# A change to a kernel

A Trainium2 kernel in raw Bass. Each change is traced through the code before it is run; then its result is given, and at the end why.

## The inputs

From the reference program:

~~~python
kernel_name = 'mk_xattn_seq_d2_seqx_r4_b6f3cc'
~~~

The reference program's inputs, by name, type and shape:

~~~text
x: float32 [8, 512, 256]
ctx_1024: float32 [8, 1601, 256]
mask_SxS_fc0: float32 [512, 512]
L0_xattn_wq: float32 [256, 256]
L0_xattn_wk: float32 [256, 256]
L0_xattn_wv: float32 [256, 256]
L0_xattn_wo: float32 [256, 256]
L0_xattn_bo: float32 [256]
L0_xattn_gq: float32 [256]
L0_xattn_gkv: float32 [256]
L1_xattn_attn_ln_w: float32 [256]
L1_xattn_attn_ln_b: float32 [256]
L1_xattn_q_w: float32 [256, 256]
L1_xattn_q_b: float32 [256]
L1_xattn_k_w: float32 [256, 256]
L1_xattn_v_w: float32 [256, 256]
L1_xattn_v_b: float32 [256]
L1_xattn_o_w: float32 [256, 256]
L1_xattn_o_b: float32 [256]
L1_xattn_cross_ln_w: float32 [256]
L1_xattn_cross_ln_b: float32 [256]
L1_xattn_cq_w: float32 [256, 256]
L1_xattn_cq_b: float32 [256]
L1_xattn_ck_w: float32 [256, 256]
L1_xattn_cv_w: float32 [256, 256]
L1_xattn_cv_b: float32 [256]
L1_xattn_co_w: float32 [256, 256]
L1_xattn_co_b: float32 [256]
L1_xattn_mlp_ln_w: float32 [256]
L1_xattn_mlp_ln_b: float32 [256]
L1_xattn_fc1_w: float32 [1024, 256]
L1_xattn_fc1_b: float32 [1024]
L1_xattn_fc2_w: float32 [256, 1024]
L1_xattn_fc2_b: float32 [256]
~~~

## The kernel

This version passes the check below. Parts that the changes do not touch are left out, as marked.

~~~python
from contextlib import ExitStack
import concourse.bass as bass
import concourse.mybir as mybir
P = 128
B, S, D = 8, 512, 256
H, DH = 16, 16
KV = 1601
F = 1024
GH = 4
NG = H // GH
GW = GH * DH
VH = DH + 1
DC = D // P
FC = F // P
NQT = S // P
KVT = -(-KV // P)
SCALE = DH ** -0.5
EPS_RMS, EPS_LN = 1e-6, 1e-5
K_PARTS = [0, 0, 0, 1, 1, 2]
Q_PARTS = [0, 1, 2, 0, 1, 0]
PR = DH * len(K_PARTS)
MR = 3
MAX_ROWS = GH * (S // P)
SB = 3
MB = 3
NP = 2
MASK_DVE = 2
NCP = 4
FLAT = GH * NG * KV
ROW_NAMES = ["L0_xattn_gq", "L0_xattn_bo", "L1_xattn_v_b", "L1_xattn_o_b",
             "L1_xattn_cv_b", "L1_xattn_co_b", "L1_xattn_fc2_b"]
COL_NAMES = ["L0_xattn_gq", "L0_xattn_gkv", "L1_xattn_attn_ln_w", "L1_xattn_attn_ln_b",
             "L1_xattn_cross_ln_w", "L1_xattn_cross_ln_b", "L1_xattn_mlp_ln_w", "L1_xattn_mlp_ln_b",
             "L1_xattn_q_b", "L1_xattn_cq_b", "L1_xattn_fc1_b"]
LOWEST = -3.4028234e38
MASK_FLOOR = -3.0e38
BF16_ONES = 1.0019379
F32 = mybir.dt.float32
BF16 = mybir.dt.bfloat16
ALU = mybir.AluOpType
ACT = mybir.ActivationFunctionType
AX = mybir.AxisListType
class Count:
    def __init__(self, sems, unit=1, start=1):
        self.sems, self.unit = sems, unit
        self.base, self.per = {}, {}
        self.total = [start] * len(sems)
    def plan(self, stage, uses, times=B):
        n = len(self.sems)
        self.base[stage] = list(self.total)
        self.per[stage] = [len(range(s, uses, n)) for s in range(n)]
        self.total = [t + times * p for t, p in zip(self.total, self.per[stage])]
    def sem(self, k):
        return self.sems[k % len(self.sems)]
    def before(self, stage, b, k):
        s = k % len(self.sems)
        fixed = (self.base[stage][s] + k // len(self.sems)) * self.unit
        return self.sems[s], b * (self.per[stage][s] * self.unit) + fixed
    def done(self, stage, b, k):
        sem, value = self.before(stage, b, k)
        return sem, value + self.unit
class Stage:
    def __init__(self, name, index, keys, masked):
        self.name, self.index, self.keys, self.masked = name, index, keys, masked
        self.KT = -(-keys // P)
        self.steps = NG * self.KT
        self.NCH = -(-keys // 512)
        width = -(-keys // self.NCH)
        self.chunks = [(c * width, min(width, keys - c * width)) for c in range(self.NCH)]
        self.rows = [min(P, keys - t * P) for t in range(self.KT)]
        self.max_uses = MAX_ROWS * self.NCH
        self.lead = 3 if self.KT > 4 else 2
        self.tail = ["turn3", "oT0", "oT1", "out0", "out1", "hT0", "hT1"]
        self.tail += {"L0": ["q0", "q1", "k0", "k1", "v0", "v1"], "self": ["q0", "q1"], "cross": []}[name]
L0, SELF, CROSS = Stage("L0", 0, KV, False), Stage("self", 1, S, True), Stage("cross", 2, KV, False)
STAGES = (L0, SELF, CROSS)
class Body:
    def __init__(self, st, kind, r=0):
        self.st, self.kind, self.r = st, kind, r
        self.b = {"first": 0, "mid": r + 1, "last": B - 1, "end": B}[kind]
        self.name = f"{st.name} {kind}"
        if kind == "first":
            self.tail_st, self.tail_b = (STAGES[st.index - 1], B - 1) if st.index else (None, None)
        else:
            self.tail_st = st
            self.tail_b = {"mid": r, "last": B - 2, "end": B - 1}[kind]
        self.small = [[] for _ in range(st.steps)]
        if kind != "end":
            for g in range(NG):
                if g:
                    self.small[g * st.KT + 1].append(("turn", g - 1))
                if self.following(g + 1):
                    self.small[(g + 1) * st.KT - st.lead].append(("max", g + 1))
        if self.tail_st is not None:
            items = self.tail_st.tail
            if kind == "end":
                at = [0] * len(items)
            elif st.KT > 4:
                at = [n for n in range(1, st.steps) if n % 3 == 1 and not self.small[n]]
            else:
                at = [1, 2, 3, 4, 5, 8, 9, 10, 11, 12, 13, 14, 15]
            for n, item in zip(at, items):
                self.small[n].append(("tail", item))
        self.order = [x for step in self.small for x in step]
    def following(self, k):
        if k < NG:
            return self.st, self.b, k
        if self.kind != "last":
            return self.st, self.b + 1, k - NG
        if self.st.index + 1 < len(STAGES):
            return STAGES[self.st.index + 1], 0, k - NG
        return None
    def share(self, i):
        if self.kind == "end":
            return None, []
        ahead = self.st.lead - 1
        g, t = divmod(i + ahead, self.st.KT)
        to = self.following(g + 1)
        if not to or (self.kind == "last" and g == NG):
            return None, []
        slots = self.st.KT - 1
        if self.kind == "first" and g == 0:
            t, slots = t - ahead, slots - ahead
        n = to[0].max_uses
        return to, [c for c in range(n) if c * slots // n == t]
    def step_of(self, item):
        for i, step in enumerate(self.small):
            if item in step:
                return i
        return None
def build(nc, a, out):
    ctx = ExitStack()
    with ctx:
        def sb(name, shape, dt=F32):
            return ctx.enter_context(nc.sbuf_tensor(name, shape, dt))
        counts = []
        def sems(name, n=1, unit=1):
            counts.append(Count([ctx.enter_context(nc.semaphore(f"{name}{i}" if n > 1 else name)) for i in range(n)], unit))
            return counts[-1]
        def sem(name):
            return ctx.enter_context(nc.semaphore(name))
        def dram(name, shape, dt=F32):
            return nc.dram_tensor(name, shape, dt).ap()
        k_dram = [dram(f"k_parts_{s.name}", (B, 3, D, s.keys), BF16) for s in STAGES]
        q_dram = [dram(f"q_parts_{s.name}", (B, 3, D, S), BF16) for s in STAGES]
        v_dram = [dram(f"v_{s.name}", (B, NG, P, s.KT * GH * VH)) for s in STAGES]
        x_dram = [dram(f"x_{i}", (B, S, D)) for i in range(4)]
        h_dram = dram("h_mlp", (B, P, DC * S))
        keys_flat = sb("keys_flat", [P, FLAT], BF16)
        keys = keys_flat[:, :].rearrange("p (g j t) -> p g j t", g=NG, j=GH)
        queries = sb("queries", [P, NG, GH, S], BF16)
        values = sb("values", [P, NG, KVT, GH, VH])
        probs = sb("probs", [P, NP, GH * S])
        v_stage = sb("v_stage", [P, NG, KVT, GH, VH])
        w_names = ["L0_xattn_wq", "L0_xattn_wk", "L0_xattn_wv", "L0_xattn_wo",
                   "L1_xattn_q_w", "L1_xattn_k_w", "L1_xattn_v_w", "L1_xattn_o_w",
                   "L1_xattn_cq_w", "L1_xattn_ck_w", "L1_xattn_cv_w", "L1_xattn_co_w"]
        weights = sb("weights", [P, len(w_names), DC, D])
        w = {n: weights[:, i] for i, n in enumerate(w_names)}
        mask_q = sb("mask_q", [P, NQT, S])
# ... lines 161 to 170 left out
        parts = sb("parts", [P, 2, 3, S], BF16)
        rows = sb("rows", [P, len(ROW_NAMES), D])
        row = {n: rows[:, i] for i, n in enumerate(ROW_NAMES)}
        cols = sb("cols", [P, len(COL_NAMES), DC])
        col = {n: cols[:, i] for i, n in enumerate(COL_NAMES[:-1])}
        fc1_b = sb("fc1_b", [P, FC])
# ... lines 177 to 180 left out
        NTT = KVT + NQT
# ... lines 182 to 184 left out
        rstd = sb("rstd", [P, NTT])
        part_max = sb("part_max", [P, GH * NQT * 4])
        neg_max = sb("neg_max", [P, GH * NQT])
        max_parts = sb("max_parts", [P, MR * GH * NQT], BF16)
        max_rows = sb("max_rows", [MR * GH * NQT, P], BF16)
        recip = sb("recip", [P, NQT, GH])
        f32_flat = keys_flat[:, :].bitcast(F32)
        c_tok = f32_flat[:, 0:KVT * D].rearrange("p (t d) -> p t d", t=KVT)
        at = KVT * D
        c_raw = f32_flat[:, at:at + DC * KV].rearrange("p (c t) -> p c t", c=DC)
        at += DC * KV
        c_norm = f32_flat[:, at:at + DC * KV].rearrange("p (c t) -> p c t", c=DC)
        c_proj = probs[:, 0].rearrange("p (i t) -> p i t", i=NCP)
        c_parts = queries[:, 0:3].rearrange("p a g t -> p (a g t)").rearrange("p (i k t) -> p i k t", i=NCP, k=3)
# ... lines 199 to 202 left out
        psum = ctx.enter_context(nc.psum_tensor("psum", [P, 8, 512], F32))
# ... lines 204 to 206 left out
        small = psum[:, 7]
        def tok(dr, b):
            return dr[bass.ds(b, 1)].rearrange("b (t p) d -> p (b t) d", p=P)
        def staged(t, r=P):
            return v_stage[0:r, :, t, :, 0:DH]
        def by_head(ap):
            return ap.rearrange("p (g j d) -> p g j d", g=NG, j=GH)
# ... lines 214 to 241 left out
        N_LOADS = len(K_PARTS) + len(Q_PARTS) + 1
# ... lines 243 to 246 left out
        masked_done = sems("masked", SB)
# ... lines 248 to 275 left out
            def _(sp):
                for c in counts:
                    for one in c.sems:
                        sp.sem_inc(one, c.unit)
        def settle(eng, name):
            eng.sem_inc(waited[name], 1)
# ... lines 282 to 306 left out
        A = "context"
# ... lines 308 to 313 left out
        for kind, _, _ in plan:
# ... lines 315 to 323 left out
        with nc.Block() as block:
            @block.sync
            def _(sp):
                def load_tokens(b):
                    full = (KVT - 1) * P
                    src = a["ctx"][bass.ds(b, 1), 0:full, :].rearrange("b (t p) d -> p (b t) d", p=P)
                    sp.dma_start(c_tok[:, 0:KVT - 1, :], src).then_inc(ctx_loaded.sem(0), 16)
                    rest = a["ctx"][bass.ds(b, 1), full:KV, :].rearrange("b p d -> p (b d)")
                    sp.dma_start(c_tok[0:KV - full, KVT - 1, :], rest).then_inc(ctx_loaded.sem(0), 16)
                    sp.dma_start(x_res[:, :, :], tok(a["x"], b)).then_inc(xin_loaded.sem(0), 16)
                def load_raw(b):
                    src = a["ctx_T"][bass.ds(b, 1)].rearrange("b (c p) t -> p (b c) t", p=P)
                    sp.dma_start(c_raw, src).then_inc(raw_loaded.sem(0), 16)
                load_tokens(0)
                def load_constant(kind, n, loaded):
                    if kind == "w":
                        sp.dma_start(w[n], a[n].rearrange("(c p) o -> p c o", p=P)).then_inc(loaded, 16)
                    if kind == "row":
                        sp.dma_start(row[n], a[n].rearrange("(a d) -> a d", a=1).broadcast_to([P, D])).then_inc(loaded, 16)
                    if kind == "col":
                        sp.dma_start(col[n], a[n + "_col"]).then_inc(loaded, 16)
# ... lines 345 to 352 left out
                def stores(b, last):
# ... lines 354 to 373 left out
                    if not last:
                        sp.wait_ge(*big_full.done(A, b, len(plan) - 1))
                        load_raw(b + 1)
                with sp.Fori(0, B - 1) as b:
# ... lines 378 to 395 left out
                def norm_rstd(b):
                    pool.wait_ge(*norm_step.done(A, b, 3))
                    nc.gpsimd.tensor_tensor(rstd[:, :], spread[:, 1, :], neg_half[:, :], ALU.pow).then_inc(rstd_made.sem(0), 1)
                def body(b, last):
                    pool.wait_ge(*hat_made.done(A, b, NTT - 1))
                    pool.wait_ge(*xn_stored.before(A, b, 0))
                    nc.gpsimd.tensor_tensor(x_new[:, :, :], x_hat[:, :, :], row["L0_xattn_gq"].unsqueeze(1).broadcast_to([P, NQT, D]),
                                            ALU.mult).then_inc(xn_made.sem(0), 1)
                    for u in range(len(splits)):
                        cw = splits[u][2][1]
                        pool.wait_ge(*c_rest_made.done(A, b, u))
                        nc.gpsimd.tensor_tensor(c_parts[:, u % NCP, 2, 0:cw], c_proj[:, u % NCP, 0:cw], c_parts[:, u % NCP, 1, 0:cw],
                                                ALU.subtract).then_inc(c_parts_made.sem(u), 1)
                        if u == norm_use and not last:
                            norm_rstd(b + 1)
# ... lines 411 to 417 left out
            def _(dve):
# ... lines 419 to 423 left out
                def norm_statistics(b):
# ... lines 425 to 437 left out
                    nc.vector.scalar_tensor_tensor(out=spread[:, 1, :], in0=spread[:, 0, :], scalar=EPS_RMS, in1=mean_var[:, :, 1],
                                                   op0=ALU.add, op1=ALU.add).then_inc(norm_step.sem(0), 1)
                def norm_apply(b):
                    dve.wait_ge(*rstd_made.done(A, b, 0))
                    dve.wait_ge(*xn_made.before(A, b, 0))
                    dve.wait_ge(*turned.before(A, b, 0))
                    for t, src, r in tiles:
                        dst = src if t < KVT else x_hat[:, t - KVT, :]
                        nc.vector.tensor_scalar(dst, src, rstd[0:r, t:t + 1], None, ALU.mult).then_inc(hat_made.sem(0), 1)
                def body(b, last_batch):
                    u = 0
                    for k, (kind, n, what) in enumerate(plan):
                        if kind in ("key", "query"):
                            cw = splits[u][2][1]
                            f, p = c_proj[:, u % NCP, 0:cw], c_parts[:, u % NCP, :, 0:cw]
                            dve.wait_ge(*c_proj_made.done(A, b, u))
                            nc.vector.tensor_tensor(f, f, p[:, 0, :], ALU.subtract).then_inc(c_rest_step.sem(u), 1)
                            dve.wait_ge(*c_rest_step.done(A, b, u))
                            nc.vector.tensor_copy(p[:, 1, :], f).then_inc(c_rest_made.sem(u), 1)
                            if u == norm_use and not last_batch:
                                norm_statistics(b + 1)
                            if u == norm_use + 3 and not last_batch:
                                norm_apply(b + 1)
                            u += 1
                        if kind == "value":
                            bias = kv_jobs[n][4]
                            dve.wait_ge(*big_full.done(A, b, k))
                            if what is v_pairs[0]:
                                dve.wait_ge(*v_stored.before(A, b, n))
                            for i, t in enumerate(what):
                                r = L0.rows[t]
                                dst = staged(t, r)
                                src = by_head(psum[0:r, k % 8, i * D:(i + 1) * D])
                                if bias is None:
                                    last = nc.vector.tensor_copy(dst, src)
                                else:
                                    last = nc.vector.tensor_tensor(dst, src, by_head(bias[0:r]), ALU.add)
                                if i + 1 < len(what):
                                    continue
                                last.then_inc(v_made.sem(0), 1)
# ... lines 478 to 485 left out
                for i, n in enumerate(("L1_xattn_q_b", "L1_xattn_cq_b")):
                    nc.vector.tensor_scalar(q_bias[:, i, :], col[n], SCALE, None, ALU.mult).then_inc(bias_made, 1)
                dve.wait_ge(bias_made, 4)
                rest = probs[:, 1].rearrange("p (t q) -> p t q", t=S // P)
                nc.vector.tensor_scalar(rest, mask_k[:, :, :], MASK_FLOOR, None, ALU.max).then_inc(mask_step, 1)
                for k in range(3):
                    dve.wait_ge(mask_step, 2 * k + 1)
# ... lines 493 to 521 left out
            def _(pe):
                pe.wait_ge(constants, 16 * n_const)
                pe.wait_ge(ident_made, 4)
                def body(b, before):
                    for k, (kind, n, what) in enumerate(plan):
                        bank = psum[:, k % 8]
                        if k < 8 and before is not None:
                            signal, use = reader[max(range(k, len(plan), 8))]
                            pe.wait_ge(*signal.done(A, before, use))
                        if k >= 8:
                            signal, use = reader[k - 8]
                            pe.wait_ge(*signal.done(A, b, use))
                        if kind == "turn":
                            pe.wait_ge(*hat_made.done(A, b, what[-1]))
                            for i, t in enumerate(what):
                                r = L0.rows[t]
                                last = nc.tensor.transpose(bank[:, i * P:i * P + r], c_tok[0:r, t, n * P:(n + 1) * P], ident[0:r, 0:r])
                        if kind == "xturn":
                            pe.wait_ge(*hat_made.done(A, b, NTT - 1))
                            for t in range(NQT):
                                last = nc.tensor.transpose(bank[:, t * P:(t + 1) * P], x_hat[:, t, n * P:(n + 1) * P], ident[:, :])
                        if kind == "key" and what == (0, L0.chunks[0]):
                            if n == 0:
                                pe.wait_ge(*turned.done(A, b, DC * len(t_groups) - 1))
                            else:
                                pe.wait_ge(*raw_loaded.done(A, b, 0))
                        if kind == "query" and n == 0:
                            pe.wait_ge(*turned.done(A, b, n_turn - 1))
                        if kind == "key":
                            o, (c0, cw) = what
                            for c in range(DC):
                                last = nc.tensor.matmul(bank[:, 0:cw], kv_jobs[n][1][:, c, o * P:(o + 1) * P],
                                                        kv_jobs[n][3][:, c, c0:c0 + cw], start=c == 0, stop=c == DC - 1)
                        if kind == "query":
                            for c in range(DC):
                                last = nc.tensor.matmul(bank[:, :], w["L0_xattn_wq"][:, c, n * P:(n + 1) * P], hT[:, c, :],
                                                        start=c == 0, stop=c == DC - 1)
                        if kind == "value":
                            for i, t in enumerate(what):
                                r = L0.rows[t]
                                for c in range(DC):
                                    last = nc.tensor.matmul(bank[0:r, i * D:(i + 1) * D], kv_jobs[n][3][:, c, t * P:t * P + r],
                                                            kv_jobs[n][2][:, c, :], start=c == 0, stop=c == DC - 1)
                        last.then_inc(big_full.sem(k), 1)
# ... lines 566 to 569 left out
        for st in STAGES:
# ... lines 571 to 585 left out
        def small_at(count, body, item, done):
            use = body.order.index(item)
            return (count.done if done else count.before)(body.name, body.r, use)
# ... lines 589 to 595 left out
        def tail_splits(st):
            return [x for x in st.tail if x[0] in "qk"]
        def bodies(eng, body):
            for st in STAGES:
                body(Body(st, "first"))
                with eng.Fori(0, B - 2) as r:
                    body(Body(st, "mid", r))
                body(Body(st, "last"))
            body(Body(CROSS, "end"))
        def steps(body):
            return range(1 if body.kind == "end" else body.st.steps)
        with nc.Block() as block:
            @block.sync
            def _(sp):
                def load_group(st, b, k):
                    g = k
                    def heads(dr, part):
                        src = dr[bass.ds(b, 1), part, g * GW:(g + 1) * GW, :]
                        return src.rearrange("b (h d) t -> (b d) h t", d=DH)
# ... lines 615 to 619 left out
                    src = v_dram[st.index][bass.ds(b, 1), g].rearrange("b p e -> (b p) e")
                    sp.dma_start(values[:, g, 0:st.KT].rearrange("p t j e -> p (t j e)"), src).then_inc(loaded, 16)
                def load_max_rows(g, moved):
                    sp.wait_ge(*moved)
# ... lines 624 to 629 left out
                def stores_done(st, b, all_of_b):
                    at = Count.done if all_of_b else Count.before
                    sp.wait_ge(*at(x_stored, st.name, b, 0))
                    for u in range(len(tail_splits(st)))[-2:]:
                        sp.wait_ge(*(parts_stored.done(st.name, b, u) if all_of_b else parts_stored.before(st.name, b, u % 2)))
                    if st is L0:
                        sp.wait_ge(*at(v_stored, st.name, b, 0))
                    if st is CROSS:
                        sp.wait_ge(*at(h_stored, st.name, b, 0))
                def store_tail(body, item):
                    st, b = body.tail_st, body.tail_b
                    if item == "out1":
                        sp.wait_ge(*small_at(small_free, body, ("tail", item), True))
                        sp.dma_start(tok(x_dram[st.index + 1], b), x_new[:, :, :]).then_inc(x_stored.sem(0), 16)
                    if item == "hT1" and st is CROSS:
                        sp.wait_ge(*small_at(small_free, body, ("tail", item), True))
                        sp.dma_start(h_dram[bass.ds(b, 1)].rearrange("b p e -> (b p) e"),
                                     hT[:, :, :].rearrange("p c t -> p (c t)")).then_inc(h_stored.sem(0), 16)
# ... lines 648 to 654 left out
                    if item == "v1":
                        sp.wait_ge(*small_at(small_free, body, ("tail", item), True))
                        dst = v_dram[1][bass.ds(b, 1)].rearrange("b g p e -> p (b g) e")
                        sp.dma_start(dst, v_stage[:, :, 0:NQT].rearrange("p g t j e -> p g (t j e)")).then_inc(v_stored.sem(0), 16)
# ... lines 659 to 661 left out
                def body(bd):
                    st, KT = bd.st, bd.st.KT
                    if bd.tail_st is not None:
                        sp.wait_ge(*t_step.before(bd.tail_st.name, bd.tail_b, 0))
                        sp.dma_start(x_res[:, :, :], tok(x_dram[bd.tail_st.index], bd.tail_b)).then_inc(res_loaded.sem(0), 16)
                    if bd.kind == "first" and bd.tail_st is not None:
                        stores_done(bd.tail_st, B - 1, False)
                    for i in steps(bd):
                        g, t = divmod(i, KT)
                        to = bd.following(g + 3) if bd.kind != "end" else None
                        if t == 1 and to:
                            if g:
                                sp.wait_ge(*pv_done.done(st.name, bd.b, g * KT - 1))
                            elif bd.kind == "first" and bd.tail_st is not None:
                                sp.wait_ge(*pv_done.done(bd.tail_st.name, B - 1, bd.tail_st.steps - 1))
                            else:
                                sp.wait_ge(*pv_done.before(st.name, bd.b, (st.steps - 1) % NP))
                            if to[0] is not st and g == 1:
                                stores_done(st, B - 2, False)
                            load_group(*to)
                        for kind, item in bd.small[i]:
                            if kind == "tail":
                                store_tail(bd, item)
                            if kind == "max":
                                load_max_rows(item % NG, small_at(small_free, bd, (kind, item), True))
                    if bd.kind == "first" and bd.tail_st is not None:
                        stores_done(bd.tail_st, B - 1, True)
                    if bd.kind == "first" and st is CROSS:
                        sp.dma_start(fc1, a["L1_xattn_fc1_w"].rearrange("(c p) f -> p c f", p=P)).then_inc(fc_loaded, 16)
                        sp.dma_start(fc2, a["L1_xattn_fc2_w"].rearrange("(c p) d -> p c d", p=P)).then_inc(fc_loaded, 16)
                    if bd.kind == "end":
                        stores_done(CROSS, B - 1, True)
                bodies(sp, body)
            @block.gpsimd
            def _(pool):
# ... lines 697 to 700 left out
                def body(bd):
                    st, b = bd.tail_st, bd.tail_b
                    if st is None:
                        return
                    pool.wait_ge(*res_loaded.done(st.name, b, 0))
                    nc.gpsimd.tensor_tensor(x_res[:, :, :], x_res[:, :, :], out_b[st.name].unsqueeze(1).broadcast_to([P, NQT, D]),
                                            ALU.add).then_inc(res_made.sem(0), 1)
                    pool.wait_ge(*t_step.done(st.name, b, 2))
                    nc.gpsimd.tensor_tensor(rstd[:, 0:NQT], spread[:, 0, 0:NQT], neg_half[:, 0:NQT], ALU.pow).then_inc(t_rstd.sem(0), 1)
                    for u in range(len(tail_splits(st))):
                        pool.wait_ge(*rest_made.done(st.name, b, u))
                        nc.gpsimd.tensor_tensor(parts[:, u % 2, 2, :], proj[:, u % 2, :], parts[:, u % 2, 1, :],
                                                ALU.subtract).then_inc(parts_made.sem(u), 1)
                bodies(pool, body)
            @block.tensor
            def _(pe):
                def group_maxima(to, some):
                    if not some:
                        return
                    st, b, k = to
                    g = k
                    if some[0] == 0:
                        pe.wait_ge(*group_loaded.done(st.name, b, k))
                    for n in some:
                        r, c = divmod(n, st.NCH)
                        j, qt = divmod(r, NQT)
                        c0, cw = st.chunks[c]
                        use = k * st.max_uses + n
                        pe.wait_ge(*m_free.before(st.name, b, use))
                        nc.tensor.matmul(m_ps[:, use % MB, 0:cw], queries[0:PR, g, j, qt * P:(qt + 1) * P],
                                         keys[0:PR, g, j, c0:c0 + cw], start=True, stop=True).then_inc(m_full.sem(use), 1)
                def turn_maxima(to, before):
                    pe.wait_ge(*before)
                    pe.wait_ge(*max_ready.done(to[0].name, to[1], to[2]))
                    nc.tensor.matmul(small[0:MR * MAX_ROWS, 0:P], max_parts[:, :], ident_b[:, :],
                                     start=True, stop=True).then_inc(small_full.sem(0), 1)
                def scores(st, b, i, heads):
                    g, t = divmod(i, st.KT)
                    r = st.rows[t]
                    if t == 0 and heads[0] == 0:
                        pe.wait_ge(*max_rows_loaded.done(st.name, b, g))
                    for j in heads:
                        use = GH * i + j
                        pe.wait_ge(*exp_done.before(st.name, b, use))
                        with_mask = st.masked and j >= MASK_DVE
                        mm = nc.tensor.matmul(s_ps[0:r, use % SB, :], keys[0:PR + MR, g, j, t * P:t * P + r],
                                              queries[0:PR + MR, g, j, :], start=True, stop=not with_mask)
                        if with_mask:
                            for k in range(3):
                                mm = nc.tensor.matmul(s_ps[:, use % SB, :], ident_b[:, :], mask_parts[:, k, t, :],
                                                      start=False, stop=k == 2)
                        mm.then_inc(s_full.sem(use), 1)
                def weighted_sums(st, b, i):
                    g, t = divmod(i, st.KT)
                    r = st.rows[t]
                    for j in range(GH):
                        pe.wait_ge(*exp_done.done(st.name, b, GH * i + j))
                    if t == 0:
                        pe.wait_ge(*o_moved.before(st.name, b, g))
                    for j in range(GH):
                        last = nc.tensor.matmul(o_ps[32 * j:32 * j + VH, :], values[0:r, g, t, j, :],
                                                probs[0:r, i % NP, j * S:(j + 1) * S], start=t == 0, stop=t == st.KT - 1,
                                                tile_position=(0, 32 * j), skip_group_check=True)
                    last.then_inc(pv_done.sem(i), 1)
                def turn_sums(bd, item, st, b, g):
                    pe.wait_ge(*small_at(small_free, bd, item, False))
                    pe.wait_ge(*o_moved.done(st.name, b, g))
                    for t in range(NQT):
                        mm = nc.tensor.transpose(small[:, t * P:(t + 1) * P], o_sum[:, t * P:(t + 1) * P], ident[:, :])
                    mm.then_inc(small_full.sem(0), 1)
                def tail(bd, what):
                    st, b = bd.tail_st, bd.tail_b
                    if what == "turn3":
                        turn_sums(bd, ("tail", what), st, b, NG - 1)
                        return
                    c = int(what[-1])
                    pe.wait_ge(*small_at(small_free, bd, ("tail", what), False))
                    if what[:2] == "oT":
                        for t in range(NQT):
                            mm = nc.tensor.transpose(small[:, t * P:(t + 1) * P], o_tok[:, t, c * P:(c + 1) * P], ident[:, :])
                    if what[:2] == "hT":
                        for t in range(NQT):
                            pe.wait_ge(*t_hat.done(st.name, b, t))
                            mm = nc.tensor.transpose(small[:, t * P:(t + 1) * P], x_hat[:, t, c * P:(c + 1) * P], ident[:, :])
                    if what[0] in "qk":
                        wt = q_w[st.name] if what[0] == "q" else k_w
                        for n in range(DC):
                            mm = nc.tensor.matmul(small[:, :], wt[:, n, c * P:(c + 1) * P], hT[:, n, :],
                                                  start=n == 0, stop=n == DC - 1)
                    if what[:3] == "out" or what[0] == "v":
                        src, wt = (oT, out_w[st.name]) if what[0] == "o" else (hT, v_w)
                        for i in range(2):
                            t = 2 * c + i
                            for n in range(DC):
                                mm = nc.tensor.matmul(small[:, i * D:(i + 1) * D], src[:, n, t * P:(t + 1) * P], wt[:, n, :],
                                                      start=n == 0, stop=n == DC - 1)
                    mm.then_inc(small_full.sem(0), 1)
                first = (L0, 0, 0)
                group_maxima(first, range(L0.max_uses))
                turn_maxima(first, small_free.before("start", 0, 0))
                pe.wait_ge(ones_set, NG)
                def body(bd):
                    for i in steps(bd):
                        to, some = bd.share(i)
                        third = -(-len(some) // 3)
                        if bd.kind != "end":
                            scores(bd.st, bd.b, i, (0, 1))
                            group_maxima(to, some[:third])
                            scores(bd.st, bd.b, i, (2, 3))
                            group_maxima(to, some[third:2 * third])
                        if i:
                            weighted_sums(bd.st, bd.b, i - 1)
                        elif bd.tail_st is not None:
                            weighted_sums(bd.tail_st, bd.tail_b, bd.tail_st.steps - 1)
                        group_maxima(to, some[2 * third:])
                        for kind, item in bd.small[i]:
                            if kind == "tail":
                                tail(bd, item)
                            if kind == "turn":
                                turn_sums(bd, (kind, item), bd.st, bd.b, item)
                            if kind == "max":
                                turn_maxima(bd.following(item), small_at(small_free, bd, (kind, item), False))
                bodies(pe, body)
            @block.scalar
            def _(act):
                def exps(st, b, i, heads):
                    r = st.rows[i % st.KT]
                    if heads[0] == 0:
                        act.wait_ge(*pv_done.before(st.name, b, i))
                    for j in heads:
                        use = GH * i + j
                        if st.masked and j < MASK_DVE:
                            act.wait_ge(*masked_done.done(st.name, b, MASK_DVE * i + j))
                        else:
                            act.wait_ge(*s_full.done(st.name, b, use))
                        nc.scalar.activation(probs[0:r, i % NP, j * S:(j + 1) * S], s_ps[0:r, use % SB, :],
                                             ACT.Exp).then_inc(exp_done.sem(use), 1)
                def move_sums(bd, st, b, g, turned_before):
                    act.wait_ge(*pv_done.done(st.name, b, (g + 1) * st.KT - 1))
                    if turned_before:
                        act.wait_ge(*turned_before)
                    nc.scalar.activation(o_sum[:, :], o_ps[:, :], ACT.Copy).then_inc(o_moved.sem(0), 1)
                def tail(bd, what):
                    st, b = bd.tail_st, bd.tail_b
                    if what[:2] not in ("oT", "hT") and what[0] not in "qk":
                        return
                    c = int(what[-1])
                    act.wait_ge(*small_at(small_full, bd, ("tail", what), True))
                    if what[:2] == "oT":
                        mv = nc.scalar.activation(oT[:, c, :], small[:, :], ACT.Copy)
                    if what[:2] == "hT":
                        if st is CROSS and c == 0:
                            act.wait_ge(*h_stored.before(st.name, b, 0))
                        mv = nc.scalar.activation(hT[:, c, :], small[:, :], ACT.Identity, bias=ln_b[st.name][:, c:c + 1],
                                                  scale=ln_w[st.name][:, c:c + 1])
                    if what[0] in "qk":
                        u = tail_splits(st).index(what)
                        act.wait_ge(*parts_stored.before(st.name, b, u))
                        for dst in (proj[:, u % 2, :], parts[:, u % 2, 0, :]):
                            if what[0] == "q":
                                mv = nc.scalar.activation(dst, small[:, :], ACT.Identity, bias=q_b[st.name][:, c:c + 1], scale=SCALE)
                            else:
                                mv = nc.scalar.activation(dst, small[:, :], ACT.Copy)
                    mv.then_inc(small_free.sem(0), 1)
                def body(bd):
                    def tails(items):
                        for kind, item in items:
                            if kind == "tail":
                                tail(bd, item)
                    for i in steps(bd):
                        g, t = divmod(i, bd.st.KT)
                        if bd.kind != "end":
                            exps(bd.st, bd.b, i, (0, 1))
                        if i:
                            tails(bd.small[i - 1][-1:])
                        if bd.kind != "end":
                            exps(bd.st, bd.b, i, (2, 3))
                        if i and t == 0:
                            before = ("turn", g - 2) if g > 1 else ("tail", "turn3")
                            move_sums(bd, bd.st, bd.b, g - 1, before in bd.order and small_at(small_full, bd, before, True))
                        if i == 0 and bd.tail_st is not None:
                            move_sums(bd, bd.tail_st, bd.tail_b, NG - 1, small_full.before(bd.name, bd.r, 0))
                        tails(bd.small[i][:-1])
                    tails(bd.small[i][-1:])
                bodies(act, body)
            @block.vector
            def _(dve):
                def group_maxima(to, some):
                    for n in some:
                        st, b, k = to
                        r, c = divmod(n, st.NCH)
                        c0, cw = st.chunks[c]
                        use = k * st.max_uses + n
                        dve.wait_ge(*m_full.done(st.name, b, use))
                        dst = part_max[:, n:n + 1]
                        if st.masked:
                            settle(dve, "dve")
                            op = nc.vector.tensor_tensor_reduce(junk[use % MB][:, 0:cw], m_ps[:, use % MB, 0:cw],
                                                                mask_q[:, r % NQT, c0:c0 + cw], 1.0, LOWEST, ALU.add, ALU.max, dst)
                        else:
                            op = nc.vector.tensor_reduce(dst, m_ps[:, use % MB, 0:cw], AX.X, ALU.max)
                        op.then_inc(m_free.sem(use), 1)
                def split_maxima(to):
                    st, b, k = to
                    end = (k + 1) * st.max_uses
                    for use in range(end - MB, end):
                        dve.wait_ge(*m_free.done(st.name, b, use))
                    n = MAX_ROWS
                    nc.vector.tensor_reduce(neg_max[:, :], part_max[:, 0:st.max_uses].rearrange("p (r c) -> p r c", c=st.NCH),
                                            AX.X, ALU.max, negate=True).then_inc(max_step.sem(0), 1)
                    dve.wait_ge(*max_step.done(st.name, b, k))
                    nc.vector.tensor_copy(max_parts[:, 0:n], neg_max[:, :]).then_inc(max_first.sem(0), 1)
                    dve.wait_ge(*max_first.done(st.name, b, k))
                    nc.vector.tensor_tensor(neg_max[:, :], neg_max[:, :], max_parts[:, 0:n], ALU.subtract).then_inc(max_rest.sem(0), 1)
                    dve.wait_ge(*max_rest.done(st.name, b, k))
                    nc.vector.tensor_copy(max_parts[:, n:2 * n], neg_max[:, :]).then_inc(max_second.sem(0), 1)
                    dve.wait_ge(*max_second.done(st.name, b, k))
                    nc.vector.tensor_tensor(max_parts[:, 2 * n:3 * n], neg_max[:, :], max_parts[:, n:2 * n],
                                            ALU.subtract).then_inc(max_ready.sem(0), 1)
                def move_maxima(full):
                    dve.wait_ge(*full)
                    nc.vector.tensor_copy(max_rows[:, :], small[0:MR * MAX_ROWS, 0:P]).then_inc(small_free.sem(0), 1)
                def add_mask(st, b, i, heads):
                    for j in heads:
                        use = GH * i + j
                        dve.wait_ge(*s_full.done(st.name, b, use))
                        nc.vector.tensor_tensor(s_ps[:, use % SB], s_ps[:, use % SB], mask_k[:, i % st.KT, :],
                                                ALU.add).then_inc(masked_done.sem(MASK_DVE * i + j), 1)
                def normalize(bd, item, st, b, g):
                    dve.wait_ge(*small_at(small_full, bd, item, True))
                    v = small[:, :].rearrange("p (t j r) -> p t j r", t=NQT, j=GH)
                    nc.vector.reciprocal(recip[:, :, :], v[:, :, :, DH]).then_inc(recip_made.sem(0), 1)
                    dve.wait_ge(*recip_made.done(st.name, b, g))
                    dst = o_tok[:, :, g * GW:(g + 1) * GW].rearrange("p t (j d) -> p t j d", j=GH)
                    nc.vector.tensor_tensor(dst, v[:, :, :, 0:DH], recip[:, :, :].unsqueeze(3).broadcast_to([P, NQT, GH, DH]),
                                            ALU.mult).then_inc(small_free.sem(0), 1)
                def norm_statistics(bd):
                    st, b = bd.tail_st, bd.tail_b
                    dve.wait_ge(*small_at(small_free, bd, ("tail", "out1"), True))
                    for t in range(NQT):
                        op = nc.vector.bn_stats(stats[:, t, :], x_new[:, t, :])
# ... lines 942 to 947 left out
                    dve.wait_ge(*t_step.done(st.name, b, 1))
                    nc.vector.tensor_scalar(spread[:, 0, 0:NQT], mean_var[:, 0:NQT, 1], EPS_LN, None, ALU.add).then_inc(t_step.sem(0), 1)
                def norm_apply(bd):
                    st, b = bd.tail_st, bd.tail_b
                    dve.wait_ge(*t_rstd.done(st.name, b, 0))
                    for t in range(NQT):
                        nc.vector.tensor_scalar(x_hat[:, t, :], x_new[:, t, :], mean_var[:, t, 0:1], rstd[:, t:t + 1],
                                                ALU.subtract, ALU.mult).then_inc(t_hat.sem(0), 1)
                def tail(bd, what):
                    st, b = bd.tail_st, bd.tail_b
                    if what == "turn3":
                        normalize(bd, ("tail", what), st, b, NG - 1)
                    if what[:3] == "out":
                        t = 2 * int(what[-1])
                        if t == 0:
                            dve.wait_ge(*res_made.done(st.name, b, 0))
                            dve.wait_ge(*x_stored.before(st.name, b, 0))
                        dve.wait_ge(*small_at(small_full, bd, ("tail", what), True))
                        nc.vector.tensor_tensor(x_new[:, t:t + 2, :], small[:, :].rearrange("p (t d) -> p t d", t=2), x_res[:, t:t + 2, :],
                                                ALU.add).then_inc(small_free.sem(0), 1)
                        if t:
                            norm_statistics(bd)
                            if bd.kind == "end":
                                norm_apply(bd)
                    if what[0] in "qk":
                        u = tail_splits(st).index(what)
                        f, p = proj[:, u % 2, :], parts[:, u % 2]
                        dve.wait_ge(*small_at(small_free, bd, ("tail", what), True))
                        nc.vector.tensor_tensor(f, f, p[:, 0, :], ALU.subtract).then_inc(rest_step.sem(u), 1)
                        dve.wait_ge(*rest_step.done(st.name, b, u))
                        nc.vector.tensor_copy(p[:, 1, :], f).then_inc(rest_made.sem(u), 1)
                    if what[0] == "v":
                        t = 2 * int(what[-1])
                        if t == 0:
                            dve.wait_ge(*v_stored.before(st.name, b, 0))
                        dve.wait_ge(*small_at(small_full, bd, ("tail", what), True))
                        for i in range(2):
                            op = nc.vector.tensor_tensor(staged(t + i), by_head(small[:, i * D:(i + 1) * D]),
                                                         by_head(row["L1_xattn_v_b"]), ALU.add)
                        op.then_inc(small_free.sem(0), 1)
                first = (L0, 0, 0)
                group_maxima(first, range(L0.max_uses))
                split_maxima(first)
                move_maxima(small_full.done("start", 0, 0))
                def body(bd):
                    def use_small(items):
                        for kind, item in items:
                            if kind == "tail":
                                tail(bd, item)
                            if kind == "turn":
                                normalize(bd, (kind, item), bd.st, bd.b, item)
                            if kind == "max":
                                move_maxima(small_at(small_full, bd, (kind, item), True))
                    for i in steps(bd):
                        to, some = bd.share(i)
                        third = -(-len(some) // 3)
                        if bd.st.masked and bd.kind != "end":
                            add_mask(bd.st, bd.b, i, range(MASK_DVE))
                        group_maxima(to, some[:third])
                        if i:
                            use_small(bd.small[i - 1][-1:])
                        if bd.kind != "end" and bd.tail_st is not None and i == bd.step_of(("tail", "out1")) + 2:
                            norm_apply(bd)
                        group_maxima(to, some[third:])
                        if some and some[-1] == to[0].max_uses - 1:
                            split_maxima(to)
                        use_small(bd.small[i][:-1])
                    use_small(bd.small[i][-1:])
                bodies(dve, body)
        M = "mlp"
        N_F = FC + NQT // 2
        for c, uses in ((h_loaded, 1), (res_loaded, 1), (res_made, 1), (x_stored, 1), (f_full, N_F), (gelu_done, FC),
                        (y_made, NQT // 2)):
            c.plan(M, uses)
        with nc.Block() as block:
            @block.sync
            def _(sp):
                def load_h(b):
                    sp.dma_start(hT[:, :, :].rearrange("p c t -> p (c t)"),
                                 h_dram[bass.ds(b, 1)].rearrange("b p e -> (b p) e")).then_inc(h_loaded.sem(0), 16)
                def load_x(b):
                    sp.dma_start(x_res[:, :, :], tok(x_dram[3], b)).then_inc(res_loaded.sem(0), 16)
                load_h(0)
                load_x(0)
                def body(b, last):
                    if not last:
                        sp.wait_ge(*f_full.done(M, b, FC - 1))
                        load_h(b + 1)
                    sp.wait_ge(*y_made.done(M, b, NQT // 2 - 1))
                    sp.dma_start(tok(out, b), x_new[:, :, :]).then_inc(x_stored.sem(0), 16)
                    if not last:
                        load_x(b + 1)
                with sp.Fori(0, B - 1) as b:
                    body(b, False)
                body(B - 1, True)
                sp.wait_ge(*x_stored.done(M, B - 1, 0))
            @block.gpsimd
            def _(pool):
                with pool.Fori(0, B) as b:
                    pool.wait_ge(*res_loaded.done(M, b, 0))
                    nc.gpsimd.tensor_tensor(x_res[:, :, :], x_res[:, :, :], row["L1_xattn_fc2_b"].unsqueeze(1).broadcast_to([P, NQT, D]),
                                            ALU.add).then_inc(res_made.sem(0), 1)
            @block.tensor
            def _(pe):
                pe.wait_ge(fc_loaded, 32)
                with pe.Fori(0, B) as b:
                    pe.wait_ge(*h_loaded.done(M, b, 0))
                    for m in range(FC):
                        pe.wait_ge(*gelu_done.before(M, b, 0))
# ... lines 1057 to 1070 left out
            def _(act):
                with act.Fori(0, B) as b:
                    for m in range(FC):
                        act.wait_ge(*f_full.done(M, b, m))
                        nc.scalar.activation(h1[:, m, :], psum[:, m], ACT.Gelu, bias=fc1_b[:, m:m + 1]).then_inc(gelu_done.sem(0), 1)
# ... lines 1076 to 1084 left out
_TURNED = [n for n in (
    "L0_xattn_wq", "L0_xattn_wk", "L0_xattn_wv", "L0_xattn_wo", "L1_xattn_q_w", "L1_xattn_k_w", "L1_xattn_v_w",
    "L1_xattn_o_w", "L1_xattn_cq_w", "L1_xattn_ck_w", "L1_xattn_cv_w", "L1_xattn_co_w", "L1_xattn_fc1_w", "L1_xattn_fc2_w")]
def kernel(**inputs):
# ... lines 1089 to 1091 left out
    laid = {}
    for name, value in inputs.items():
        value = np.asarray(value)
        if name in _TURNED:
            laid[name] = np.ascontiguousarray(value.T)
        elif name == "ctx_1024":
            laid["ctx"] = np.ascontiguousarray(value)
            laid["ctx_T"] = np.ascontiguousarray(value.transpose(0, 2, 1))
        elif name == "mask_SxS_fc0":
            laid["mask"] = np.ascontiguousarray(value)
            laid["mask_T"] = np.ascontiguousarray(value.T)
        elif name in ROW_NAMES or name == "x":
            laid[name] = np.ascontiguousarray(value)
        if name in COL_NAMES:
# ... lines 1106 to 1108 left out
    for name, value in laid.items():
        arrays[f"in_{name}"] = value
        a[name] = nc.dram_tensor(f"in_{name}", value.shape, mybir.dt.from_np(value.dtype), kind="ExternalInput").ap()
    out = nc.dram_tensor("out_x", (B, S, D), F32, kind="ExternalOutput").ap()
# ... lines 1113 to 1116 left out
~~~

## The check

Each version is built for the chip and then run in the instruction-level simulator with its race detector on. The run must end, and the outputs must be finite and agree with the reference within bounds. A version can fail by a data race, a semaphore race, a deadlock, NaN or inf, wrong values, a read of memory that it has not written, or a refusal by the build. The simulator fills memory that was never written with NaN and refuses most reads of bytes that still belong to an earlier tile.

## Change 1, to the kernel above

~~~diff
--- before.py
+++ after.py
@@ -25,6 +25,7 @@
 MB = 3
 NP = 2
 MASK_DVE = 2
+SUMS_AFTER = 1
 NCP = 4
 FLAT = GH * NG * KV
 ROW_NAMES = ["L0_xattn_gq", "L0_xattn_bo", "L1_xattn_v_b", "L1_xattn_o_b",
@@ -802,17 +803,15 @@
                 def body(bd):
                     for i in steps(bd):
                         to, some = bd.share(i)
-                        third = -(-len(some) // 3)
-                        if bd.kind != "end":
-                            scores(bd.st, bd.b, i, (0, 1))
-                            group_maxima(to, some[:third])
-                            scores(bd.st, bd.b, i, (2, 3))
-                            group_maxima(to, some[third:2 * third])
-                        if i:
-                            weighted_sums(bd.st, bd.b, i - 1)
-                        elif bd.tail_st is not None:
-                            weighted_sums(bd.tail_st, bd.tail_b, bd.tail_st.steps - 1)
-                        group_maxima(to, some[2 * third:])
+                        for j in range(GH):
+                            if bd.kind != "end":
+                                scores(bd.st, bd.b, i, (j,))
+                            if j == SUMS_AFTER:
+                                if i:
+                                    weighted_sums(bd.st, bd.b, i - 1)
+                                elif bd.tail_st is not None:
+                                    weighted_sums(bd.tail_st, bd.tail_b, bd.tail_st.steps - 1)
+                            group_maxima(to, some[len(some) * j // GH:len(some) * (j + 1) // GH])
                         for kind, item in bd.small[i]:
                             if kind == "tail":
                                 tail(bd, item)
~~~

### Trace

1. The hunks, in order.
 - Hunk 1 adds the constant `SUMS_AFTER = 1`. It touches no buffer.
 - Hunk 2 changes only the tensor queue's `body`. Before, a step ran scores 0,1; a third of the maxima; scores 2,3; a third; `weighted_sums`; the rest. Now it runs score 0; a quarter; score 1; `weighted_sums`; a quarter; score 2; a quarter; score 3; a quarter. Touched by order, among others: `s_ps` (SB=3), `m_ps` (MB=3), `o_ps`, `probs`, and semaphores `s_full`, `exp_done`, `m_full`, `m_free`, `pv_done`, `o_moved`. The vector, scalar and sync queues keep their order.

2. Coverage of the slices. `some[len(some) * j // GH:len(some) * (j + 1) // GH]` for j=0..3 with length 6 gives 0:1, 1:3, 3:4, 4:6. With length 22 it gives 0:5, 5:11, 11:16, 16:22. Each use appears once and in ascending order, so the `m_full` counts keep their meaning. With an empty list (`None, []`), every slice is empty and `group_maxima` returns at `if not some`. The wait at `some[0] == 0` also survives: an empty first slice leaves use 0 in the next nonempty one.

3. Does the earlier `weighted_sums` ask for an exp that cannot come? At step i it waits for `exp_done.done` of uses 4(i-1)..4i-1. Their scores were all issued in step i-1. The scalar queue does `exps(i-1, (2, 3))` before anything of step i. Buffer reuse: score 4i waits for exp 4i-3 and score 4i+1 for exp 4i-2, both older. At i=0 the tail stage's last step is used, as before. This closes: no exp of step i is required by the sums.

4. The accumulator hand-off. At t==0, `pe.wait_ge(*o_moved.before(st.name, b, g))` is met at step g*KT+1. The scalar queue performs `move_sums(... g - 1)` in step g*KT after `exps(..., (2, 3))`, whose scores were issued in that earlier step. It needs `pv_done` of g*KT-1, now issued after score 1 of step g*KT, before that step's end. No cycle is found. `probs` slots: `exps(i)` waits for `pv_done.before(i)`, that is step i-2's sums, issued during step i-1. The `kind == "end"` body issues only sums at j=1, then the tail items; that is consistent.

5. Overwriting of keys. The sync queue's `load_group(*to)` waits for `pv_done.done(st.name, bd.b, g * KT - 1)`, or at g=0 for the preceding batch's or stage's equivalent. All scores of the group being replaced stand earlier on the tensor queue than that sum. The Trainium skill states that matmuls start and complete in program order, so that wait covers them. `load_group` itself is partly left out.

6. The new interleaving puts maxima between score 0 and score 1. Can the vector queue always free an `m_ps` buffer there? `group_maxima` on the tensor queue has `pe.wait_ge(*m_free.before(st.name, b, use))` with three buffers, so three uses run without progress by the vector queue in the step and the fourth needs the first of them freed. On the vector queue an unmasked step begins with `group_maxima(to, some[:third])`, so it drains at once. A masked step (the self stage) first runs `add_mask(bd.st, bd.b, i, range(MASK_DVE))`, which for j=0 and j=1 does `dve.wait_ge(*s_full.done(st.name, b, use))`. Thus in the self stage a first slice longer than 3 would be fatal, and its sizes must be counted.

7. L0 sizes. KV=1601 gives KT=13, NCH=4, `max_uses` = 16*4 = 64, lead 3. Usual slots are 12, giving 5 or 6 maxima per step; the first body's g=0 has 10 slots, giving 6 or 7. First slices are 1. The vector queue frees a third (2 or 3) before `use_small`, and there is no mask. The tail item left over from step i-1 needs the scalar queue past `exps(i,(0,1))`; the tensor queue reaches score 1 after one maximum. No block here.

8. Self sizes inside the stage. S=512 gives KT=4, NCH=1, `max_uses` 16, lead 2. Usual slots 3: c*3//16 gives 6, 5, 5. First slices are 1. In the first body's g=0 slots are 2: 8 and 8, first slices 2. All at most 3. The earlier uses are already freed, since the vector queue finishes the maxima of step i-1 before `add_mask` of step i. These steps pass, and so the run reaches the end of the stage.

9. Self, body "last" (b=7), step i=11. `ahead` = 1, so `divmod(12, 4)` = (3, 0): g=3, t=0. `following(4)`: k=4 is not below NG, `kind` is "last", and index 1+1 < 3, so it returns `(CROSS, 0, 0)`. The exit `g == NG` does not apply, since g=3. `to[0].max_uses` is CROSS's 64, spread over `slots` = SELF's KT-1 = 3. c*64-test: c*3//64 == 0 holds for c=0..21, so `some` has 22 entries. The first slice is `some[0:22 * 1 // 4]` = 0..4, five maxima before score 1.

10. Execution of that step. The tensor queue issues score use 44 (`GH * 11 + 0`), waits for the CROSS group 0 load (required in this step before too), and issues maxima 0, 1, 2 into `m_ps` 0, 1, 2. Maximum 3 waits for `m_free.before("cross", 0, 3)`, which is base plus 3//3 = 1 increment on semaphore 0: the vector queue must have reduced use 0 of CROSS.

11. The vector queue at i=11: `add_mask` j=0 waits `s_full` for use 44, which comes. j=1 waits `s_full` for use 45. Use 45 is `scores(bd.st, bd.b, i, (1,))`, behind maximum 3 on the tensor queue. The reduction that increments `m_free` for CROSS use 0 is in `group_maxima(to, some[:third])`, after `add_mask` on the vector queue. Can another instruction supply either increment? `m_free` is incremented only by `op.then_inc(m_free.sem(use), 1)` on the vector queue (the start-up increment is already in `base`), and `s_full` only by `mm.then_inc(s_full.sem(use), 1)`. Can the tensor queue go past its wait? The skill allows only weight loads to be pulled ahead; matmuls stay in order. The wait cycle is closed.

12. The old order issued scores 0 and 1 before any maxima, so `add_mask` could complete and the vector queue then drained. That ordering guarantee went away with the hunk. Steps 12 and 13 of the same body would have 21 entries each, again with first slices of five.

13. Weighing. Slices, sums, `o_ps` hand-off, `probs` reuse and key loads close; no race or unsupported operand was found, and values would be unchanged. The step 9 to 11 cycle does not depend on timing: five maxima meet three buffers on every schedule, at the passage from the self stage to the cross stage. The forecast is a hang with the tensor queue at `m_free` and the vector queue at `s_full`.

Verdict before the run: it deadlocks (chance of passing: 3 in 100).

### Result

The version deadlocked.

~~~text
DeadlockException: Deadlock detected!
simulate(): machine quiescent with 30 timeline(s) still parked — deadlock:
  core 0 I-17600: parked on SemWait { wait: SyncWait { sync_type: semaphore, id: 169, ant_name: Some("masked2"), wait_mode: sem_ge_imm, wait_value: Some(79), wait_reg: None }, receive_overhead_ns: 8 }
  core 0 I-23065: parked on SemWait { wait: SyncWait { sync_type: semaphore, id: 164, ant_name: Some("scores_ready0"), wait_mode: sem_ge_imm, wait_value: Some(731), wait_reg: None }, receive_overhead_ns: 7 }
  core 0 I-2486: parked on SemWait { wait: SyncWait { sync_type: semaphore, id: 127, ant_name: Some("parts_made0"), wait_mode: sem_ge_imm, wait_value: Some(24), wait_reg: None }, receive_overhead_ns: 0 }
[cut]
~~~

## Trying a fix

Steps 9 to 11 found it. masked2 at 79 is 1 + 7 * 10 + 8: masked use 23, head 1 of self step 11. scores_ready0, likely `s_full`, at 731 is score use 45, behind five maxima. The slice before score 1 must hold at most MB maxima in a masked stage.

~~~diff
--- before.py
+++ after.py
@@ -804,4 +804,7 @@
                     for i in steps(bd):
                         to, some = bd.share(i)
+                        cuts = [len(some) * j // GH for j in range(GH + 1)]
+                        if bd.st.masked:
+                            cuts[1] = min(cuts[1], MB)
                         for j in range(GH):
                             if bd.kind != "end":
@@ -812,5 +815,5 @@
                                 elif bd.tail_st is not None:
                                     weighted_sums(bd.tail_st, bd.tail_b, bd.tail_st.steps - 1)
-                            group_maxima(to, some[len(some) * j // GH:len(some) * (j + 1) // GH])
+                            group_maxima(to, some[cuts[j]:cuts[j + 1]])
                         for kind, item in bd.small[i]:
                             if kind == "tail":
~~~

All earlier maxima are reduced before `add_mask` of a step, so three fit the buffers and score 1 always follows. The cuts become 0, 3, 11, 16, 22, still covering each use once. The vector queue then frees eight maxima before waiting on item q0, whose scalar move needs only heads 0 and 1. The remaining risk is a second wait cycle or race in the cross stage, which the hang hid; the traced waits there close. Chance of passing: 91 in 100.

The patched version passed the check.

The run confirms that the cap on `cuts[1]` cures the hang; the patched version was not run on a chip. It keeps the per-head interleave and gives up two maxima between scores 0 and 1 in steps 11 to 13 of the last self body, which then follow score 1. The cap guards only the slice after head 0: with `MASK_DVE` above 2, the slices before the last masked head would need a joint bound.

## Why change 1 failed

The rule comes from the code's own waits. Before the last score that `add_mask` needs, the tensor queue may issue at most `MB` maxima, because on the vector queue `group_maxima(to, some[:third])` follows `add_mask`. The kernel before the change issued scores 0 and 1 ahead of any maxima.

A chip would hang too (not run): the code's waits form the cycle, and the Trainium skill gives in-order matmuls and a strict FIFO vector queue.

The trace in hindsight. The forecast of a deadlock was right. Steps 9 to 11 decided it, and they hold. Recounted, the slices of steps 7 and 8 (1 for 5, 6 or 7 entries; 2 for 8) and the 21 entries of step 12 hold too.

The parked waits settle that L0 and the earlier self batches ran through, as steps 7 and 8 claimed. `parts_made0` at 24 = 17 + 6 + 1 is likely the store of q0 for batch 6, whose item the scalar queue had not reached, so it follows from the hang. Step 5 rested partly on the left-out `load_group`, step 10 on its CROSS load; neither carried the finding. The trace named no second fault, and the pass of the patched version shows none behind the first.

To carry over. When work is re-interleaved on one queue only, compare the largest run between two points, including at a stage boundary where the next stage's count is larger, with the buffer count and with what the consuming queue must finish before it drains.
